# Re-partitioning of the PSUM banks among the transpose, pair-sum and top-MLP stages of a raw-Bass DLRM tower, with the matching waits on TensorE and ScalarE

A Trainium2 kernel in raw Bass, reviewed for correctness before it was run.

## The reference

~~~python
import numpy as np
import jax
import jax.numpy as jnp
def _softmax(x, axis=-1):
    return jax.nn.softmax(x, axis=axis)
def _gelu(x):
    return jax.nn.gelu(x, approximate=True)
def _silu(x):
    return jax.nn.silu(x)
def _sigmoid(x):
    return jax.nn.sigmoid(x)
def _layernorm(x, axis=-1, eps=1e-05):
    m = jnp.mean(x, axis=axis, keepdims=True)
    v = jnp.var(x, axis=axis, keepdims=True)
    return (x - m) / jnp.sqrt(v + eps)
def _scatter_add(tgt, idx, src, axis=0):
    return tgt.at[idx].add(src)
def _segment_sum(src, seg, n):
    return jax.ops.segment_sum(src, seg, n)
kernel_name = 'mk_dlrm_tower_d1_rec_r8_52ee7f'
def setup_inputs(seed: int=0):
    np.random.seed(seed)
    _w = jnp.asarray
    def _rec_inputs():
        import jax
        import jax.numpy as jnp
        _tk = jax.random.key(seed)
        dense_ctx = jax.random.normal(jax.random.fold_in(_tk, 190), (2048, 16), jnp.float32)
        ids = jnp.stack([jax.random.randint(jax.random.fold_in(_tk, 200 + f), (2048,), 0, v, jnp.int32) for f, v in enumerate([1000, 1000, 1250, 1250, 12500, 1000, 125000, 125000, 1000, 125000, 1000, 125000, 1250, 125000, 1250, 125000, 1000, 1000, 125000, 12500, 12500, 1250, 1000, 1250, 1250, 1250, 1250, 1250, 12500, 12500, 1250, 1000, 1250, 1000, 1000, 12500, 1000, 1000, 1000, 1250])], axis=1)
        tbl_0 = 0.05 * jax.random.normal(jax.random.fold_in(_tk, 500 + 0), (1000, 32), jnp.float32)
        tbl_1 = 0.05 * jax.random.normal(jax.random.fold_in(_tk, 500 + 1), (1000, 32), jnp.float32)
        tbl_2 = 0.05 * jax.random.normal(jax.random.fold_in(_tk, 500 + 2), (1250, 32), jnp.float32)
        tbl_3 = 0.05 * jax.random.normal(jax.random.fold_in(_tk, 500 + 3), (1250, 32), jnp.float32)
        tbl_4 = 0.05 * jax.random.normal(jax.random.fold_in(_tk, 500 + 4), (12500, 32), jnp.float32)
        tbl_5 = 0.05 * jax.random.normal(jax.random.fold_in(_tk, 500 + 5), (1000, 32), jnp.float32)
        tbl_6 = 0.05 * jax.random.normal(jax.random.fold_in(_tk, 500 + 6), (125000, 32), jnp.float32)
        tbl_7 = 0.05 * jax.random.normal(jax.random.fold_in(_tk, 500 + 7), (125000, 32), jnp.float32)
        tbl_8 = 0.05 * jax.random.normal(jax.random.fold_in(_tk, 500 + 8), (1000, 32), jnp.float32)
        tbl_9 = 0.05 * jax.random.normal(jax.random.fold_in(_tk, 500 + 9), (125000, 32), jnp.float32)
        tbl_10 = 0.05 * jax.random.normal(jax.random.fold_in(_tk, 500 + 10), (1000, 32), jnp.float32)
        tbl_11 = 0.05 * jax.random.normal(jax.random.fold_in(_tk, 500 + 11), (125000, 32), jnp.float32)
        tbl_12 = 0.05 * jax.random.normal(jax.random.fold_in(_tk, 500 + 12), (1250, 32), jnp.float32)
        tbl_13 = 0.05 * jax.random.normal(jax.random.fold_in(_tk, 500 + 13), (125000, 32), jnp.float32)
        tbl_14 = 0.05 * jax.random.normal(jax.random.fold_in(_tk, 500 + 14), (1250, 32), jnp.float32)
        tbl_15 = 0.05 * jax.random.normal(jax.random.fold_in(_tk, 500 + 15), (125000, 32), jnp.float32)
        tbl_16 = 0.05 * jax.random.normal(jax.random.fold_in(_tk, 500 + 16), (1000, 32), jnp.float32)
        tbl_17 = 0.05 * jax.random.normal(jax.random.fold_in(_tk, 500 + 17), (1000, 32), jnp.float32)
        tbl_18 = 0.05 * jax.random.normal(jax.random.fold_in(_tk, 500 + 18), (125000, 32), jnp.float32)
        tbl_19 = 0.05 * jax.random.normal(jax.random.fold_in(_tk, 500 + 19), (12500, 32), jnp.float32)
        tbl_20 = 0.05 * jax.random.normal(jax.random.fold_in(_tk, 500 + 20), (12500, 32), jnp.float32)
        tbl_21 = 0.05 * jax.random.normal(jax.random.fold_in(_tk, 500 + 21), (1250, 32), jnp.float32)
        tbl_22 = 0.05 * jax.random.normal(jax.random.fold_in(_tk, 500 + 22), (1000, 32), jnp.float32)
        tbl_23 = 0.05 * jax.random.normal(jax.random.fold_in(_tk, 500 + 23), (1250, 32), jnp.float32)
        tbl_24 = 0.05 * jax.random.normal(jax.random.fold_in(_tk, 500 + 24), (1250, 32), jnp.float32)
        tbl_25 = 0.05 * jax.random.normal(jax.random.fold_in(_tk, 500 + 25), (1250, 32), jnp.float32)
        tbl_26 = 0.05 * jax.random.normal(jax.random.fold_in(_tk, 500 + 26), (1250, 32), jnp.float32)
        tbl_27 = 0.05 * jax.random.normal(jax.random.fold_in(_tk, 500 + 27), (1250, 32), jnp.float32)
        tbl_28 = 0.05 * jax.random.normal(jax.random.fold_in(_tk, 500 + 28), (12500, 32), jnp.float32)
        tbl_29 = 0.05 * jax.random.normal(jax.random.fold_in(_tk, 500 + 29), (12500, 32), jnp.float32)
        tbl_30 = 0.05 * jax.random.normal(jax.random.fold_in(_tk, 500 + 30), (1250, 32), jnp.float32)
        tbl_31 = 0.05 * jax.random.normal(jax.random.fold_in(_tk, 500 + 31), (1000, 32), jnp.float32)
        tbl_32 = 0.05 * jax.random.normal(jax.random.fold_in(_tk, 500 + 32), (1250, 32), jnp.float32)
        tbl_33 = 0.05 * jax.random.normal(jax.random.fold_in(_tk, 500 + 33), (1000, 32), jnp.float32)
        tbl_34 = 0.05 * jax.random.normal(jax.random.fold_in(_tk, 500 + 34), (1000, 32), jnp.float32)
        tbl_35 = 0.05 * jax.random.normal(jax.random.fold_in(_tk, 500 + 35), (12500, 32), jnp.float32)
        tbl_36 = 0.05 * jax.random.normal(jax.random.fold_in(_tk, 500 + 36), (1000, 32), jnp.float32)
        tbl_37 = 0.05 * jax.random.normal(jax.random.fold_in(_tk, 500 + 37), (1000, 32), jnp.float32)
        tbl_38 = 0.05 * jax.random.normal(jax.random.fold_in(_tk, 500 + 38), (1000, 32), jnp.float32)
        tbl_39 = 0.05 * jax.random.normal(jax.random.fold_in(_tk, 500 + 39), (1250, 32), jnp.float32)
        _rk = jax.random.fold_in(_tk, 7)
        W_top1 = 0.0354441 * jax.random.normal(jax.random.fold_in(_tk, 801), (796, 512), jnp.float32)
        W_top2 = 0.0441942 * jax.random.normal(jax.random.fold_in(_tk, 802), (512, 256), jnp.float32)
        W_top3 = 0.0625 * jax.random.normal(jax.random.fold_in(_tk, 803), (256, 1), jnp.float32)
        b_top1 = jnp.zeros((512,), jnp.float32)
        b_top2 = jnp.zeros((256,), jnp.float32)
        return (dense_ctx, ids, tbl_0, tbl_1, tbl_2, tbl_3, tbl_4, tbl_5, tbl_6, tbl_7, tbl_8, tbl_9, tbl_10, tbl_11, tbl_12, tbl_13, tbl_14, tbl_15, tbl_16, tbl_17, tbl_18, tbl_19, tbl_20, tbl_21, tbl_22, tbl_23, tbl_24, tbl_25, tbl_26, tbl_27, tbl_28, tbl_29, tbl_30, tbl_31, tbl_32, tbl_33, tbl_34, tbl_35, tbl_36, tbl_37, tbl_38, tbl_39, W_top1, b_top1, W_top2, b_top2, W_top3)
    dense_ctx, ids, tbl_0, tbl_1, tbl_2, tbl_3, tbl_4, tbl_5, tbl_6, tbl_7, tbl_8, tbl_9, tbl_10, tbl_11, tbl_12, tbl_13, tbl_14, tbl_15, tbl_16, tbl_17, tbl_18, tbl_19, tbl_20, tbl_21, tbl_22, tbl_23, tbl_24, tbl_25, tbl_26, tbl_27, tbl_28, tbl_29, tbl_30, tbl_31, tbl_32, tbl_33, tbl_34, tbl_35, tbl_36, tbl_37, tbl_38, tbl_39, W_top1, b_top1, W_top2, b_top2, W_top3 = _rec_inputs()
    def _L0_rec_setup():
        import itertools
        import jax, jax.numpy as jnp
        import numpy as np
        B, F, D = (512, 40, 32)
        P = F * (F - 1) // 2
        def _pair_indices(num_fields):
            pairs = np.array(list(itertools.combinations(range(num_fields), 2)), dtype=np.int32)
            return (pairs[:, 0], pairs[:, 1])
        key = jax.random.key(seed)
        k1, k2 = jax.random.split(key)
        x = jax.random.normal(k1, (B, F, D), dtype=jnp.float32)
        W = jax.random.normal(k2, (P, D, D), dtype=jnp.float32) * 0.05
        return {'x': x, 'W': W}
    _L0_rec_all = _L0_rec_setup()
    _L0_rec_in = {k: v for k, v in _L0_rec_all.items() if k in ('W',)}
    del _L0_rec_all
    return {'dense_ctx': dense_ctx, 'ids': ids, 'tbl_0': tbl_0, 'tbl_1': tbl_1, 'tbl_2': tbl_2, 'tbl_3': tbl_3, 'tbl_4': tbl_4, 'tbl_5': tbl_5, 'tbl_6': tbl_6, 'tbl_7': tbl_7, 'tbl_8': tbl_8, 'tbl_9': tbl_9, 'tbl_10': tbl_10, 'tbl_11': tbl_11, 'tbl_12': tbl_12, 'tbl_13': tbl_13, 'tbl_14': tbl_14, 'tbl_15': tbl_15, 'tbl_16': tbl_16, 'tbl_17': tbl_17, 'tbl_18': tbl_18, 'tbl_19': tbl_19, 'tbl_20': tbl_20, 'tbl_21': tbl_21, 'tbl_22': tbl_22, 'tbl_23': tbl_23, 'tbl_24': tbl_24, 'tbl_25': tbl_25, 'tbl_26': tbl_26, 'tbl_27': tbl_27, 'tbl_28': tbl_28, 'tbl_29': tbl_29, 'tbl_30': tbl_30, 'tbl_31': tbl_31, 'tbl_32': tbl_32, 'tbl_33': tbl_33, 'tbl_34': tbl_34, 'tbl_35': tbl_35, 'tbl_36': tbl_36, 'tbl_37': tbl_37, 'tbl_38': tbl_38, 'tbl_39': tbl_39, 'W_top1': W_top1, 'b_top1': b_top1, 'W_top2': W_top2, 'b_top2': b_top2, 'W_top3': W_top3, 'L0_rec_W': _L0_rec_in['W']}
def reference(dense_ctx, ids, tbl_0, tbl_1, tbl_2, tbl_3, tbl_4, tbl_5, tbl_6, tbl_7, tbl_8, tbl_9, tbl_10, tbl_11, tbl_12, tbl_13, tbl_14, tbl_15, tbl_16, tbl_17, tbl_18, tbl_19, tbl_20, tbl_21, tbl_22, tbl_23, tbl_24, tbl_25, tbl_26, tbl_27, tbl_28, tbl_29, tbl_30, tbl_31, tbl_32, tbl_33, tbl_34, tbl_35, tbl_36, tbl_37, tbl_38, tbl_39, W_top1, b_top1, W_top2, b_top2, W_top3, L0_rec_W):
    import jax
    import jax.numpy as jnp
    def _L0_rec_ref(x, W):
        import itertools
        import jax, jax.numpy as jnp
        import numpy as np
        B, F, D = (512, 40, 32)
        P = F * (F - 1) // 2
        def _pair_indices(num_fields):
            pairs = np.array(list(itertools.combinations(range(num_fields), 2)), dtype=np.int32)
            return (pairs[:, 0], pairs[:, 1])
        fi, fj = _pair_indices(x.shape[1])
        S = W + jnp.swapaxes(W, 1, 2)
        xi = x[:, fi, :]
        xj = x[:, fj, :]
        out = jnp.einsum('bpd,pde,bpe->bp', xi, S, xj)
        return out
    e = jnp.stack([tbl_0[ids[:, 0]], tbl_1[ids[:, 1]], tbl_2[ids[:, 2]], tbl_3[ids[:, 3]], tbl_4[ids[:, 4]], tbl_5[ids[:, 5]], tbl_6[ids[:, 6]], tbl_7[ids[:, 7]], tbl_8[ids[:, 8]], tbl_9[ids[:, 9]], tbl_10[ids[:, 10]], tbl_11[ids[:, 11]], tbl_12[ids[:, 12]], tbl_13[ids[:, 13]], tbl_14[ids[:, 14]], tbl_15[ids[:, 15]], tbl_16[ids[:, 16]], tbl_17[ids[:, 17]], tbl_18[ids[:, 18]], tbl_19[ids[:, 19]], tbl_20[ids[:, 20]], tbl_21[ids[:, 21]], tbl_22[ids[:, 22]], tbl_23[ids[:, 23]], tbl_24[ids[:, 24]], tbl_25[ids[:, 25]], tbl_26[ids[:, 26]], tbl_27[ids[:, 27]], tbl_28[ids[:, 28]], tbl_29[ids[:, 29]], tbl_30[ids[:, 30]], tbl_31[ids[:, 31]], tbl_32[ids[:, 32]], tbl_33[ids[:, 33]], tbl_34[ids[:, 34]], tbl_35[ids[:, 35]], tbl_36[ids[:, 36]], tbl_37[ids[:, 37]], tbl_38[ids[:, 38]], tbl_39[ids[:, 39]]], axis=1)
    z = _L0_rec_ref(e, L0_rec_W)
    z = z.reshape(z.shape[0], -1)
    h = jnp.concatenate([z, dense_ctx], axis=1)
    h = jnp.maximum(h @ W_top1 + b_top1, 0.0)
    h = jnp.maximum(h @ W_top2 + b_top2, 0.0)
    y = h @ W_top3
    return y
_drawn_inputs = setup_inputs
def setup_inputs(seed=0):
    import zlib
    import numpy as np
    out = dict(_drawn_inputs(seed))
    spreads = {'b_top1': (0.0, 0.1), 'b_top2': (0.0, 0.1)}
    factors = {'tbl_0': 8.0,
     'tbl_1': 8.0,
     'tbl_2': 8.0,
     'tbl_3': 7.435,
     'tbl_4': 7.811,
     'tbl_5': 7.666,
     'tbl_6': 8.0,
     'tbl_7': 7.752,
     'tbl_8': 7.629,
     'tbl_9': 7.367,
     'tbl_10': 7.732,
     'tbl_11': 8.0,
     'tbl_12': 7.426,
     'tbl_13': 7.823,
     'tbl_14': 7.858,
     'tbl_15': 8.0,
     'tbl_16': 8.0,
     'tbl_17': 7.489,
     'tbl_18': 8.0,
     'tbl_19': 8.0,
     'tbl_20': 7.614,
     'tbl_21': 8.0,
     'tbl_22': 7.884,
     'tbl_23': 7.144,
     'tbl_24': 8.0,
     'tbl_25': 8.0,
     'tbl_26': 7.58,
     'tbl_27': 8.0,
     'tbl_28': 7.849,
     'tbl_29': 7.954,
     'tbl_30': 7.918,
     'tbl_31': 7.133,
     'tbl_32': 8.0,
     'tbl_33': 7.99,
     'tbl_34': 7.835,
     'tbl_35': 7.559,
     'tbl_36': 8.0,
     'tbl_37': 8.0,
     'tbl_38': 8.0,
     'tbl_39': 7.747}
    for name, (base, spread) in spreads.items():
        noise = np.random.default_rng([zlib.crc32(name.encode()), seed]).standard_normal(out[name].shape)
        drawn = base * np.exp(spread * noise) if base else spread * noise
        out[name] = jnp.asarray(drawn.astype(out[name].dtype))
    for name, factor in factors.items():
        out[name] = (out[name] * factor).astype(out[name].dtype)
    return out
~~~

## The kernel before

This version failed with a data race:

~~~text
PsumBankConflict: PSUM bank conflict (core 0): Activation READ(z_ps) and the earlier PE WRITE(z_ps) both use PSUM bank 6, partitions 0-31, and nothing orders them: the earlier instruction is PE instruction #76 and engine Activation is only synchronized with PE instructions through #64. Two engines may not access one 2048-byte PSUM bank within the same 32-partition quadrant at the same time, reads included and whether or not their bytes overlap (here partitions 0-127 on PE and 0-127 on Activation): the bank is one single-ported RAM per partition and the hardware does not arbitrate. On trn2 the NEFF runs to completion and NRT reports TRAINIUM_NC_ERROR_TYPE_PSUM_COLLISION (NRT_EXEC_COMPLETED_WITH_ERR, code 1004), a colliding read can return corrupted data and a colliding Activation or DVE write is mostly dropped; measured for every pairing of a PE write, an Activation read or write and a DVE read or write in one block, clean across quadrants and across banks. Order the two with a semaphore wait, or put them on different banks. (neuron-cc's scheduler fences such pairs, in a pass concourse does not run; Tile serializes the accesses to each PSUM bank.)
Prior Instruction I-2038 :  PE Matmult out=[dt.float32@z_ps_set+128:[[512, 128], [1, 128]]] in=[dt.float32@ident_set:[[128, 128], [1, 128]], dt.float32@products_set+4115:[[8192, 128], [32, 128]]] start_tensor_calc=False stop_tensor_calc=False tile_size=(128, 128) tile_position=(0, 0) 
[cut]
~~~

~~~python
import concourse.bass as bass
from concourse import mybir
from contextlib import ExitStack
F32 = mybir.dt.float32
F32R = mybir.dt.float32r
I32 = mybir.dt.int32
ALU = mybir.AluOpType
ACT = mybir.ActivationFunctionType
AX = mybir.AxisListType
def dlrm_tower_program(nc, ids, tables, pair_w, dense_t, w1, b1, w2, b2, w3, out):
    BATCH, FIELDS = ids.shape
    PAIRS, DIM, _ = pair_w.shape
    B = 128
    TILES = BATCH // B
    NDENSE = dense_t.shape[0]
    H1, H2 = w1.shape[1], w2.shape[1]
    M1, M2 = H1 // 128, H2 // 128
    row_start = [0]
    for i in range(FIELDS - 1):
        row_start.append(row_start[-1] + FIELDS - 1 - i)
    CH = 32
    BANK = 16
    CHUNKS = -(-PAIRS // CH)
    GRP = 128
    CPG = GRP // CH
    FULL = PAIRS // GRP
    REST = PAIRS - FULL * GRP
    GROUPS = FULL + 1
    E_DVE = 15
    SUMS = DIM - E_DVE + 1
    UNIT = 8
    UNITS = FIELDS // UNIT
    BATCHF = 4
    BATCHES = FIELDS // BATCHF
    def pieces(lo, hi, cut):
        at = lo
        while at < hi:
            i = max(r for r in range(FIELDS - 1) if row_start[r] <= at)
            end = min(hi, row_start[i + 1], (at // cut + 1) * cut)
            yield i, at, end
            at = end
    def chunk(c):
        return c * CH, min((c + 1) * CH, PAIRS)
    UNIT_SLOT = [0, 2, 6, 10, 14]
    BATCH_SLOT = [0, 1, 4, 5, 8, 9, 12, 13, 16, 17]
    TOP1_SLOT = 5
    TOP2_SLOT = 20
    TOP3_SLOT = 24
    part_len = [SUMS // 4 + (k < SUMS % 4) for k in range(4)]
    part_at = [sum(part_len[:k]) for k in range(5)]
    K1 = FULL + 1
    top1_steps = [(m, k) for m in range(M1) for k in range(K1)]
    top2_steps = [(m, k) for m in range(M2) for k in range(M1)]
    QUARTERS = 128 // DIM
    QP = PAIRS // QUARTERS
    PIECE = 39
    NPIECE = QP // PIECE
    PC = PIECE * DIM
    with ExitStack() as ctx:
        def sb(name, shape, dt=F32):
            return ctx.enter_context(nc.sbuf_tensor(name, shape, dt))
        def ps(name, shape):
            return ctx.enter_context(nc.psum_tensor(name, shape, F32))
        def sem(name):
            return ctx.enter_context(nc.semaphore(name))
        s_stack = sb("s_stack", [128, PAIRS * DIM], F32R)
        products = sb("products", [128, 2, GRP * DIM])
        products_rest = sb("products_rest", [128, REST * DIM])
        x_rows = [sb(f"x_rows{h}", [128, FIELDS * DIM]) for h in range(2)]
        x_split = sb("x_split", [128, 2, UNIT, 4, DIM], F32R)
        x_stack = sb("x_stack", [128, FIELDS, B], F32R)
        ids_sb = [sb(f"ids_sb{h}", [128, FIELDS], I32) for h in range(2)]
        partial = sb("partial", [128, 2, GRP])
        partial_rest = sb("partial_rest", [128, REST])
        z_t = sb("z_t", [128, 2, K1, B])
        h1_t = sb("h1_t", [128, M1, B])
        h2_t = sb("h2_t", [128, M2, B])
        y_row = sb("y_row", [1, 2, B])
        w1_sb = sb("w1_sb", [128, K1, H1])
        w2_sb = sb("w2_sb", [128, M1, H2])
        w3_sb = sb("w3_sb", [128, M2])
        b1_sb = sb("b1_sb", [128, M1])
        b2_sb = sb("b2_sb", [128, M2])
        ident = sb("ident", [128, 128])
        ident_r = sb("ident_r", [128, 128], F32R)
        room = products[:, :, :].rearrange("p a n -> p (a n)")
        w_in = [room[:, k * PC:(k + 1) * PC] for k in range(2)]
        s_sum = room[:, 2 * PC:3 * PC]
        s_hi = [room[:, (3 + k) * PC:(4 + k) * PC].bitcast(F32R) for k in range(2)]
        s_lo = room[:, 5 * PC:6 * PC].bitcast(F32R)
        prod_ps = [ps(f"prod_ps{k}", [128, CH * DIM]) for k in range(2)]
        xt_ps = [ps(f"xt_ps{k}", [128, BATCHF, B]) for k in range(2)]
        z_ps = ps("z_ps", [128, 4, B])
        top_ps = ps("top_ps", [128, 4, B])
        ids_loaded = [sem(f"ids_loaded{h}") for h in range(2)]
        x_gathered = [sem(f"x_gathered{h}") for h in range(2)]
        dense_loaded = [sem(f"dense_loaded{h}") for h in range(2)]
        w_loaded = [sem(f"w_loaded{k}") for k in range(2)]
        w_turned = sem("w_turned")
        s_summed = sem("s_summed")
        s_hi_made = sem("s_hi_made")
        s_lo_made = sem("s_lo_made")
        s_placed = sem("s_placed")
        s_placed_hi = [sem(f"s_placed_hi{k}") for k in range(2)]
        gathers_begun = sem("gathers_begun")
        ids_begun = sem("ids_begun")
        weights_loaded = sem("weights_loaded")
        ident_made = sem("ident_made")
        ident_r_made = sem("ident_r_made")
        hi_made = sem("hi_made")
        lo_made = sem("lo_made")
        split_made = sem("split_made")
        xt_made = sem("xt_made")
        x_stacked = sem("x_stacked")
        t_made = sem("t_made")
        multiplied = sem("multiplied")
        part_summed = sem("part_summed")
        z_summed = sem("z_summed")
        z_stored = sem("z_stored")
        l1_summed = sem("l1_summed")
        h1_stored = sem("h1_stored")
        l2_summed = sem("l2_summed")
        h2_stored = sem("h2_stored")
        y_summed = sem("y_summed")
        y_stored = sem("y_stored")
        y_written = sem("y_written")
        def after(it, h, per_tile, n):
            return it * (2 * per_tile) + (h * per_tile + n)
        def wait(engine, semaphore, value):
            if not isinstance(value, int) or value > 0:
                engine.wait_ge(semaphore, value)
        block = ctx.enter_context(nc.Block())
        @block.sync
        def _(sp):
            def place_lo(sp, k):
                sp.wait_ge(s_lo_made, k + 1)
                for q in range(QUARTERS):
                    at = (q * QP + k * PIECE) * DIM
                    for r in (2, 3):
                        sp.dma_start(s_stack[r * DIM:(r + 1) * DIM, at:at + PC].bitcast(F32),
                                     s_lo[q * DIM:(q + 1) * DIM, :].bitcast(F32)).then_inc(s_placed, 16)
            for h in range(2):
                sp.dma_start(ids_sb[h][:, :], ids[h * B:(h + 1) * B, :]).then_inc(ids_loaded[h], 16)
            w_view = pair_w.rearrange("(q p) d e -> q d p e", q=QUARTERS)
            for k in range(NPIECE):
                if k >= 2:
                    sp.wait_ge(s_summed, k - 1)
                for q in range(QUARTERS):
                    sp.dma_start(
                        w_in[k % 2][q * DIM:(q + 1) * DIM, :].rearrange("d (p e) -> d p e", e=DIM),
                        w_view[q, :, k * PIECE:(k + 1) * PIECE, :]).then_inc(w_loaded[k % 2], 16)
                if k >= 1:
                    place_lo(sp, k - 1)
            place_lo(sp, NPIECE - 1)
            def tile(it, h):
                row = it * (2 * B) + h * B
                if not isinstance(it, int):
                    row = sp.snap(row)
                    sp.wait_ge(x_gathered[h], it * (16 * FIELDS))
                    sp.sem_inc(ids_begun, 1)
                    sp.dma_start(ids_sb[h][:, :], ids[bass.ds(row, B), :]).then_inc(ids_loaded[h], 16)
                if not isinstance(it, int):
                    sp.wait_ge(l1_summed, after(it, h, M1, -M1))
                    sp.sem_inc(ids_begun, 1)
                sp.dma_start(z_t[REST:REST + NDENSE, h, FULL, :],
                             dense_t[:, bass.ds(row, B)]).then_inc(dense_loaded[h], 16)
            tile(0, 0)
            tile(0, 1)
            with sp.Fori(1, TILES // 2) as it:
                tile(it, 0)
                tile(it, 1)
        @block.gpsimd
        def _(pool):
            nc.gpsimd.memset(ident[:, :], 1.0).then_inc(ident_made, 1)
            pool.wait_ge(ident_made, 1)
            nc.gpsimd.affine_select(out=ident[:, :], in_=ident[:, :], compare_op=ALU.is_equal, fill=0.0,
                                    base=0, pattern=[[1, 128]], channel_multiplier=-1).then_inc(ident_made, 1)
            def tile(it, h):
                wait(pool, multiplied, after(it, h, CHUNKS, -CHUNKS))
                pool.wait_ge(ids_loaded[h], (it + 1) * 16)
                pool.sem_inc(gathers_begun, 1)
                for f in range(FIELDS):
                    pool.indirect_dma_start(
                        x_rows[h][:, f * DIM:(f + 1) * DIM], None, tables[f],
                        bass.IndirectOffsetOnAxis(ap=ids_sb[h][:, f:f + 1], axis=0)).then_inc(x_gathered[h], 16)
            tile(0, 0)
            tile(0, 1)
            with pool.Fori(1, TILES // 2) as it:
                tile(it, 0)
                tile(it, 1)
        @block.scalar
        def _(act):
            act.dma_start(w1_sb[:, 0:FULL, :],
                          w1[0:FULL * GRP, :].rearrange("(k p) n -> p k n", p=128)).then_inc(weights_loaded, 16)
            act.dma_start(w1_sb[0:REST + NDENSE, FULL, :], w1[FULL * GRP:, :]).then_inc(weights_loaded, 16)
            act.dma_start(w2_sb[:, :, :], w2.rearrange("(k p) n -> p k n", p=128)).then_inc(weights_loaded, 16)
            act.dma_start(w3_sb[:, :], w3[:, :]).then_inc(weights_loaded, 16)
            act.dma_start(b1_sb[:, :], b1[:, :]).then_inc(weights_loaded, 16)
            act.dma_start(b2_sb[:, :], b2[:, :]).then_inc(weights_loaded, 16)
            act.wait_ge(ident_made, 2)
            nc.scalar.activation(ident_r[:, :], ident[:, :], ACT.Copy).then_inc(ident_r_made, 1)
            for k in range(NPIECE):
                act.wait_ge(s_summed, k + 1)
                if k >= 2:
                    act.wait_ge(s_placed_hi[k % 2], (k // 2) * 16 * 2 * QUARTERS)
                    act.wait_ge(s_lo_made, k - 1)
                nc.scalar.activation(s_hi[k % 2], s_sum, ACT.Copy).then_inc(s_hi_made, 1)
                act.wait_ge(s_hi_made, k + 1)
                for q in range(QUARTERS):
                    at = (q * QP + k * PIECE) * DIM
                    for r in (0, 1):
                        act.dma_start(s_stack[r * DIM:(r + 1) * DIM, at:at + PC].bitcast(F32),
                                      s_hi[k % 2][q * DIM:(q + 1) * DIM, :].bitcast(F32)).then_inc(s_placed_hi[k % 2], 16)
            def field_view(h, u):
                return x_rows[h][:, u * UNIT * DIM:(u + 1) * UNIT * DIM].rearrange("p (f d) -> p f d", d=DIM)
            def split_unit(it, h, u):
                s = (UNITS * h + u) % 2
                if u == 0:
                    act.wait_ge(x_gathered[h], (it + 1) * (16 * FIELDS))
                wait(act, xt_made, after(it, h, BATCHES, 2 * (u - 1)))
                nc.scalar.activation(x_split[:, s, :, 0::2, :],
                                     field_view(h, u).unsqueeze(2).to_broadcast([128, UNIT, 2, DIM]),
                                     ACT.Copy).then_inc(hi_made, 1)
                act.wait_ge(lo_made, after(it, h, UNITS, u + 1))
                nc.scalar.activation(x_split[:, s, :, 3, :], x_split[:, s, :, 1, :],
                                     ACT.Copy).then_inc(split_made, 1)
            def stack_batch(it, h, b):
                act.wait_ge(xt_made, after(it, h, BATCHES, b + 1))
                nc.scalar.activation(x_stack[:, b * BATCHF:(b + 1) * BATCHF, :], xt_ps[b % 2][:, :, :],
                                     ACT.Copy).then_inc(x_stacked, 1)
            def store_z(it, h, g):
                act.wait_ge(z_summed, after(it, h, GROUPS, g + 1))
                if g == 0:
                    wait(act, l1_summed, after(it, h, M1, -M1))
                if g < FULL:
                    nc.scalar.activation(z_t[:, h, g, :], z_ps[:, g % 2, :], ACT.Copy).then_inc(z_stored, 1)
                else:
                    nc.scalar.activation(z_t[0:REST, h, g, :], z_ps[0:REST, 2, :], ACT.Copy).then_inc(z_stored, 1)
            def store_h1(it, h, m):
                act.wait_ge(l1_summed, after(it, h, M1, m + 1))
                nc.scalar.activation(h1_t[:, m, :], top_ps[:, m, :], ACT.Relu,
                                     bias=b1_sb[:, m:m + 1]).then_inc(h1_stored, 1)
            def store_h2(it, h, m):
                act.wait_ge(l2_summed, after(it, h, M2, m + 1))
                nc.scalar.activation(h2_t[:, m, :], top_ps[:, m, :], ACT.Relu,
                                     bias=b2_sb[:, m:m + 1]).then_inc(h2_stored, 1)
            def store_y(it, h, row):
                act.wait_ge(y_summed, after(it, h, 1, 1))
                wait(act, y_written, after(it, h, 16, -16))
                nc.scalar.activation(y_row[0:1, h, :], top_ps[0:1, 2, :], ACT.Copy).then_inc(y_stored, 1)
                act.wait_ge(y_stored, after(it, h, 1, 1))
                act.dma_start(out[bass.ds(row, B), :].rearrange("b o -> o b"),
                              y_row[0:1, h, :]).then_inc(y_written, 16)
            top1_end = [TOP1_SLOT + (K1 * (m + 1) - 1) // 2 for m in range(M1)]
            top2_end = [TOP2_SLOT + (M1 * (m + 1) - 1) // 2 for m in range(M2)]
            def tile(it, h, before):
                for s in range(CHUNKS):
                    if s in UNIT_SLOT:
                        split_unit(it, h, UNIT_SLOT.index(s))
                    if s in BATCH_SLOT:
                        stack_batch(it, h, BATCH_SLOT.index(s))
                    if before and s == 3:
                        store_z(*before[:2], FULL - 1)
                        store_z(*before[:2], FULL)
                    if s >= 8 and s % 4 == 0:
                        store_z(it, h, s // 4 - 2)
                    if before:
                        for m in range(M1):
                            if s == top1_end[m]:
                                if m == 0:
                                    act.wait_ge(weights_loaded, 16 * 6)
                                store_h1(*before[:2], m)
                        for m in range(M2):
                            if s == top2_end[m]:
                                store_h2(*before[:2], m)
                        if s == TOP3_SLOT:
                            store_y(*before)
            tile(0, 0, None)
            tile(0, 1, (0, 0, 0))
            with act.Fori(1, TILES // 2) as it:
                tile(it, 0, (it - 1, 1, it * (2 * B) - B))
                tile(it, 1, (it, 0, it * (2 * B)))
            last = TILES // 2 - 1
            store_z(last, 1, FULL - 1)
            store_z(last, 1, FULL)
            for m in range(M1):
                store_h1(last, 1, m)
            for m in range(M2):
                store_h2(last, 1, m)
            store_y(last, 1, BATCH - B)
            act.wait_ge(y_written, 16 * TILES)
        @block.vector
        def _(dve):
            for k in range(NPIECE):
                dve.wait_ge(w_loaded[k % 2], 16 * QUARTERS * (k // 2 + 1))
                if k >= 1:
                    dve.wait_ge(s_hi_made, k)
                    dve.wait_ge(s_lo_made, k)
                nc.vector.transpose(s_sum, w_in[k % 2]).then_inc(w_turned, 1)
                dve.wait_ge(w_turned, k + 1)
                nc.vector.tensor_tensor(s_sum, s_sum, w_in[k % 2], ALU.add).then_inc(s_summed, 1)
                dve.wait_ge(s_summed, k + 1)
                dve.wait_ge(s_hi_made, k + 1)
                if k >= 1:
                    dve.wait_ge(s_placed, k * 16 * 2 * QUARTERS)
                nc.vector.tensor_tensor(s_lo, s_sum, s_hi[k % 2].bitcast(F32), ALU.subtract).then_inc(s_lo_made, 1)
            def low_part(it, h, u):
                s = (UNITS * h + u) % 2
                if u == 0:
                    dve.wait_ge(x_gathered[h], (it + 1) * (16 * FIELDS))
                dve.wait_ge(hi_made, after(it, h, UNITS, u + 1))
                nc.vector.tensor_tensor(
                    x_split[:, s, :, 1, :],
                    x_rows[h][:, u * UNIT * DIM:(u + 1) * UNIT * DIM].rearrange("p (f d) -> p f d", d=DIM),
                    x_split[:, s, :, 0, :].bitcast(F32), ALU.subtract).then_inc(lo_made, 1)
            def multiply(it, h, c):
                lo, hi = chunk(c)
                g = c // CPG
                if c % CPG == 0 and g < FULL:
                    wait(dve, z_summed, after(it, h, GROUPS, g - 1 if g >= 2 else g - 2))
                if g == FULL:
                    wait(dve, z_summed, after(it, h, GROUPS, 0))
                dve.wait_ge(t_made, after(it, h, CHUNKS, c + 1))
                for i, a, b in pieces(lo, hi, CH):
                    j = i + 1 + a - row_start[i]
                    if g < FULL:
                        at = (a - g * GRP) * DIM
                        dst = products[:, g % 2, at:at + (b - a) * DIM]
                    else:
                        dst = products_rest[:, (a - lo) * DIM:(b - lo) * DIM]
                    last = nc.vector.tensor_tensor(
                        dst, prod_ps[(CHUNKS * h + c) % 2][:, (a - lo) * DIM:(b - lo) * DIM],
                        x_rows[h][:, j * DIM:(j + b - a) * DIM], ALU.mult)
                last.then_inc(multiplied, 1)
            def sum_part(it, h, g):
                dve.wait_ge(multiplied, after(it, h, CHUNKS, min(CPG * (g + 1), CHUNKS)))
                if g < FULL:
                    wait(dve, z_summed, after(it, h, GROUPS, g - 1 if g >= 2 else g - 2))
                    nc.vector.tensor_reduce(
                        partial[:, g % 2, :],
                        products[:, g % 2, :].rearrange("p (n e) -> p n e", e=DIM)[:, :, 0:E_DVE],
                        AX.X, ALU.add).then_inc(part_summed, 1)
                else:
                    nc.vector.tensor_reduce(
                        partial_rest[:, :], products_rest[:, :].rearrange("p (n e) -> p n e", e=DIM),
                        AX.X, ALU.add).then_inc(part_summed, 1)
            def tile(it, h, before):
                low_part(it, h, 0)
                if before:
                    sum_part(*before, FULL - 1)
                    sum_part(*before, FULL)
                for c in range(CHUNKS):
                    multiply(it, h, c)
                    if c in UNIT_SLOT[1:]:
                        low_part(it, h, UNIT_SLOT.index(c))
                    if c >= CPG and c % CPG == 0 and c // CPG <= FULL - 1:
                        sum_part(it, h, c // CPG - 1)
            tile(0, 0, None)
            tile(0, 1, (0, 0))
            with dve.Fori(1, TILES // 2) as it:
                tile(it, 0, (it - 1, 1))
                tile(it, 1, (it, 0))
            sum_part(TILES // 2 - 1, 1, FULL - 1)
            sum_part(TILES // 2 - 1, 1, FULL)
        @block.tensor
        def _(pe):
            def turn_batch(it, h, b):
                u = b * BATCHF // UNIT
                s = (UNITS * h + u) % 2
                pe.wait_ge(split_made, after(it, h, UNITS, u + 1))
                wait(pe, x_stacked, after(it, h, BATCHES, b - 1))
                for k in range(BATCHF):
                    f = (b * BATCHF + k) % UNIT
                    last = nc.tensor.matmul(xt_ps[b % 2][:, k, :],
                                            x_split[:, s, f, :, :].rearrange("p r d -> p (r d)"),
                                            ident_r[:, :], start=True, stop=True)
                last.then_inc(xt_made, 1)
            def row_products(it, h, c):
                lo, hi = chunk(c)
                wait(pe, multiplied, after(it, h, CHUNKS, c - 1))
                waited = -1
                for i, a, b in pieces(lo, hi, BANK):
                    if i // BATCHF > waited:
                        waited = i // BATCHF
                        pe.wait_ge(x_stacked, after(it, h, BATCHES, waited + 1))
                    last = nc.tensor.matmul(
                        prod_ps[(CHUNKS * h + c) % 2][:, (a - lo) * DIM:(b - lo) * DIM],
                        x_stack[:, i, :], s_stack[:, a * DIM:b * DIM], start=True, stop=True)
                last.then_inc(t_made, 1)
            def sum_group(it, h, g, part):
                if part == 0:
                    pe.wait_ge(multiplied, after(it, h, CHUNKS, CPG * (g + 1)))
                    wait(pe, z_stored, after(it, h, GROUPS, g - 1 if g >= 2 else g - 2))
                p = products[:, g % 2, :].rearrange("p (n e) -> p n e", e=DIM)
                for n in range(part_at[part], part_at[part + 1]):
                    if n < SUMS - 1:
                        lhs = p[:, :, E_DVE + n]
                    else:
                        pe.wait_ge(part_summed, after(it, h, GROUPS, g + 1))
                        lhs = partial[:, g % 2, :]
                    last = nc.tensor.matmul(z_ps[:, g % 2, :], lhs, ident[:, :],
                                            start=(n == 0), stop=(n == SUMS - 1))
                if part == 3:
                    last.then_inc(z_summed, 1)
            def sum_rest(it, h):
                pe.wait_ge(part_summed, after(it, h, GROUPS, GROUPS))
                wait(pe, z_stored, after(it, h, GROUPS, 0))
                nc.tensor.matmul(z_ps[0:REST, 2, :], partial_rest[:, :], ident[:, :],
                                 start=True, stop=True).then_inc(z_summed, 1)
            def layer1(it, h, step):
                m, k = top1_steps[step]
                if step == 0:
                    pe.wait_ge(weights_loaded, 16 * 6)
                    pe.wait_ge(dense_loaded[h], (it + 1) * 16)
                    pe.wait_ge(z_stored, after(it, h, GROUPS, GROUPS))
                    wait(pe, y_stored, after(it, h, 1, 0))
                rows = 128 if k < FULL else REST + NDENSE
                last = nc.tensor.matmul(top_ps[:, m, :], w1_sb[0:rows, k, m * 128:(m + 1) * 128],
                                        z_t[0:rows, h, k, :], start=(k == 0), stop=(k == K1 - 1))
                if k == K1 - 1:
                    last.then_inc(l1_summed, 1)
            def layer2(it, h, step):
                m, k = top2_steps[step]
                if step == 0:
                    pe.wait_ge(h1_stored, after(it, h, M1, M1))
                last = nc.tensor.matmul(top_ps[:, m, :], w2_sb[:, k, m * 128:(m + 1) * 128],
                                        h1_t[:, k, :], start=(k == 0), stop=(k == M1 - 1))
                if k == M1 - 1:
                    last.then_inc(l2_summed, 1)
            def layer3(it, h):
                pe.wait_ge(h2_stored, after(it, h, M2, M2))
                for k in range(M2):
                    last = nc.tensor.matmul(top_ps[0:1, 2, :], w3_sb[:, k:k + 1], h2_t[:, k, :],
                                            start=(k == 0), stop=(k == M2 - 1))
                last.then_inc(y_summed, 1)
            def tile(it, h, before):
                for s in range(CHUNKS):
                    if s in BATCH_SLOT:
                        turn_batch(it, h, BATCH_SLOT.index(s))
                    row_products(it, h, s)
                    if before and s < 4:
                        sum_group(*before, FULL - 1, s)
                    if before and s == 3:
                        sum_rest(*before)
                    if s >= 5:
                        sum_group(it, h, (s - 5) // 4, (s - 5) % 4)
                    if before:
                        for n in range(2 * (s - TOP1_SLOT), 2 * (s - TOP1_SLOT) + 2):
                            if 0 <= n < len(top1_steps):
                                layer1(*before, n)
                        for n in range(2 * (s - TOP2_SLOT), 2 * (s - TOP2_SLOT) + 2):
                            if 0 <= n < len(top2_steps):
                                layer2(*before, n)
                        if s == TOP3_SLOT:
                            layer3(*before)
            pe.wait_ge(ident_made, 2)
            pe.wait_ge(ident_r_made, 1)
            pe.wait_ge(s_placed, NPIECE * 16 * 2 * QUARTERS)
            pe.wait_ge(s_placed_hi[0], -(-NPIECE // 2) * 16 * 2 * QUARTERS)
            pe.wait_ge(s_placed_hi[1], (NPIECE // 2) * 16 * 2 * QUARTERS)
            tile(0, 0, None)
            tile(0, 1, (0, 0))
            with pe.Fori(1, TILES // 2) as it:
                tile(it, 0, (it - 1, 1))
                tile(it, 1, (it, 0))
            last_tile = (TILES // 2 - 1, 1)
            for part in range(4):
                sum_group(*last_tile, FULL - 1, part)
            sum_rest(*last_tile)
            for n in range(len(top1_steps)):
                layer1(*last_tile, n)
            for n in range(len(top2_steps)):
                layer2(*last_tile, n)
            layer3(*last_tile)
N_TABLES = 40
def kernel(**inputs):
    import numpy as _np
    import concourse.bacc as _bacc
    from concourse import mybir as _mybir
    from concourse.bass_utils import run_bass_kernel_spmd as _run
    nc = _bacc.Bacc("TRN2", target_bir_lowering=False, num_devices=1)
    arrays = {}
    def dram(name, a):
        a = _np.ascontiguousarray(a)
        arrays[name] = a
        return nc.dram_tensor(name, a.shape, _mybir.dt.from_np(a.dtype), kind="ExternalInput").ap()
    ids = dram("ids_dram", inputs["ids"])
    tables = [dram(f"tbl_{f}_dram", inputs[f"tbl_{f}"]) for f in range(N_TABLES)]
    pair_w = dram("pair_w_dram", inputs["L0_rec_W"])
    dense_t = dram("dense_t_dram", _np.asarray(inputs["dense_ctx"]).T)
    w1, w2 = (dram(f"{n}_dram", inputs[n]) for n in ("W_top1", "W_top2"))
    b1, b2, w3 = (dram(f"{n}_dram", _np.asarray(inputs[n]).reshape(-1, 128).T)
                  for n in ("b_top1", "b_top2", "W_top3"))
    out = nc.dram_tensor("out_0_dram", (ids.shape[0], 1), _mybir.dt.float32, kind="ExternalOutput").ap()
    dlrm_tower_program(nc, ids, tables, pair_w, dense_t, w1, b1, w2, b2, w3, out)
    r = _run(nc, [arrays], core_ids=[0])
    return r.results[0]["out_0_dram"]
~~~

## The change

The kernel streams 16 batch tiles through gather, hi/lo split, pairwise bilinear products, a mixed VectorE/TensorE sum and a three-layer MLP, all with hand-placed semaphores. The change keeps TensorE from writing a PSUM bank that ScalarE is reading. The pair sums get two banks that alternate by group, paid for by shrinking the transpose buffer to one bank. The top-MLP bank is now read only after a whole layer has been written, and the waits on both engines are adjusted to the new ownership.

~~~diff
--- before.py
+++ after.py
@@ -88,10 +88,10 @@
         s_sum = room[:, 2 * PC:3 * PC]
         s_hi = [room[:, (3 + k) * PC:(4 + k) * PC].bitcast(F32R) for k in range(2)]
         s_lo = room[:, 5 * PC:6 * PC].bitcast(F32R)
         prod_ps = [ps(f"prod_ps{k}", [128, CH * DIM]) for k in range(2)]
-        xt_ps = [ps(f"xt_ps{k}", [128, BATCHF, B]) for k in range(2)]
-        z_ps = ps("z_ps", [128, 4, B])
+        xt_ps = ps("xt_ps", [128, BATCHF, B])
+        z_ps = [ps(f"z_ps{k}", [128, 4, B]) for k in range(2)]
         top_ps = ps("top_ps", [128, 4, B])
         ids_loaded = [sem(f"ids_loaded{h}") for h in range(2)]
         x_gathered = [sem(f"x_gathered{h}") for h in range(2)]
         dense_loaded = [sem(f"dense_loaded{h}") for h in range(2)]
@@ -225,24 +225,24 @@
                 nc.scalar.activation(x_split[:, s, :, 3, :], x_split[:, s, :, 1, :],
                                      ACT.Copy).then_inc(split_made, 1)
             def stack_batch(it, h, b):
                 act.wait_ge(xt_made, after(it, h, BATCHES, b + 1))
-                nc.scalar.activation(x_stack[:, b * BATCHF:(b + 1) * BATCHF, :], xt_ps[b % 2][:, :, :],
+                nc.scalar.activation(x_stack[:, b * BATCHF:(b + 1) * BATCHF, :], xt_ps[:, :, :],
                                      ACT.Copy).then_inc(x_stacked, 1)
             def store_z(it, h, g):
                 act.wait_ge(z_summed, after(it, h, GROUPS, g + 1))
                 if g == 0:
                     wait(act, l1_summed, after(it, h, M1, -M1))
                 if g < FULL:
-                    nc.scalar.activation(z_t[:, h, g, :], z_ps[:, g % 2, :], ACT.Copy).then_inc(z_stored, 1)
+                    nc.scalar.activation(z_t[:, h, g, :], z_ps[g % 2][:, 0, :], ACT.Copy).then_inc(z_stored, 1)
                 else:
-                    nc.scalar.activation(z_t[0:REST, h, g, :], z_ps[0:REST, 2, :], ACT.Copy).then_inc(z_stored, 1)
+                    nc.scalar.activation(z_t[0:REST, h, g, :], z_ps[FULL % 2][0:REST, 0, :], ACT.Copy).then_inc(z_stored, 1)
             def store_h1(it, h, m):
-                act.wait_ge(l1_summed, after(it, h, M1, m + 1))
+                act.wait_ge(l1_summed, after(it, h, M1, M1))
                 nc.scalar.activation(h1_t[:, m, :], top_ps[:, m, :], ACT.Relu,
                                      bias=b1_sb[:, m:m + 1]).then_inc(h1_stored, 1)
             def store_h2(it, h, m):
-                act.wait_ge(l2_summed, after(it, h, M2, m + 1))
+                act.wait_ge(l2_summed, after(it, h, M2, M2))
                 nc.scalar.activation(h2_t[:, m, :], top_ps[:, m, :], ACT.Relu,
                                      bias=b2_sb[:, m:m + 1]).then_inc(h2_stored, 1)
             def store_y(it, h, row):
                 act.wait_ge(y_summed, after(it, h, 1, 1))
@@ -250,10 +250,10 @@
                 nc.scalar.activation(y_row[0:1, h, :], top_ps[0:1, 2, :], ACT.Copy).then_inc(y_stored, 1)
                 act.wait_ge(y_stored, after(it, h, 1, 1))
                 act.dma_start(out[bass.ds(row, B), :].rearrange("b o -> o b"),
                               y_row[0:1, h, :]).then_inc(y_written, 16)
-            top1_end = [TOP1_SLOT + (K1 * (m + 1) - 1) // 2 for m in range(M1)]
-            top2_end = [TOP2_SLOT + (M1 * (m + 1) - 1) // 2 for m in range(M2)]
+            top1_end = TOP1_SLOT + (K1 * M1 - 1) // 2
+            top2_end = TOP2_SLOT + (M1 * M2 - 1) // 2
             def tile(it, h, before):
                 for s in range(CHUNKS):
                     if s in UNIT_SLOT:
                         split_unit(it, h, UNIT_SLOT.index(s))
@@ -264,15 +264,14 @@
                         store_z(*before[:2], FULL)
                     if s >= 8 and s % 4 == 0:
                         store_z(it, h, s // 4 - 2)
                     if before:
-                        for m in range(M1):
-                            if s == top1_end[m]:
-                                if m == 0:
-                                    act.wait_ge(weights_loaded, 16 * 6)
+                        if s == top1_end:
+                            act.wait_ge(weights_loaded, 16 * 6)
+                            for m in range(M1):
                                 store_h1(*before[:2], m)
-                        for m in range(M2):
-                            if s == top2_end[m]:
+                        if s == top2_end:
+                            for m in range(M2):
                                 store_h2(*before[:2], m)
                         if s == TOP3_SLOT:
                             store_y(*before)
             tile(0, 0, None)
@@ -367,12 +366,12 @@
             def turn_batch(it, h, b):
                 u = b * BATCHF // UNIT
                 s = (UNITS * h + u) % 2
                 pe.wait_ge(split_made, after(it, h, UNITS, u + 1))
-                wait(pe, x_stacked, after(it, h, BATCHES, b - 1))
+                wait(pe, x_stacked, after(it, h, BATCHES, b))
                 for k in range(BATCHF):
                     f = (b * BATCHF + k) % UNIT
-                    last = nc.tensor.matmul(xt_ps[b % 2][:, k, :],
+                    last = nc.tensor.matmul(xt_ps[:, k, :],
                                             x_split[:, s, f, :, :].rearrange("p r d -> p (r d)"),
                                             ident_r[:, :], start=True, stop=True)
                 last.then_inc(xt_made, 1)
             def row_products(it, h, c):
@@ -389,24 +388,24 @@
                 last.then_inc(t_made, 1)
             def sum_group(it, h, g, part):
                 if part == 0:
                     pe.wait_ge(multiplied, after(it, h, CHUNKS, CPG * (g + 1)))
-                    wait(pe, z_stored, after(it, h, GROUPS, g - 1 if g >= 2 else g - 2))
+                    wait(pe, z_stored, after(it, h, GROUPS, g - 1 if g >= 2 else -g))
                 p = products[:, g % 2, :].rearrange("p (n e) -> p n e", e=DIM)
                 for n in range(part_at[part], part_at[part + 1]):
                     if n < SUMS - 1:
                         lhs = p[:, :, E_DVE + n]
                     else:
                         pe.wait_ge(part_summed, after(it, h, GROUPS, g + 1))
                         lhs = partial[:, g % 2, :]
-                    last = nc.tensor.matmul(z_ps[:, g % 2, :], lhs, ident[:, :],
+                    last = nc.tensor.matmul(z_ps[g % 2][:, 0, :], lhs, ident[:, :],
                                             start=(n == 0), stop=(n == SUMS - 1))
                 if part == 3:
                     last.then_inc(z_summed, 1)
             def sum_rest(it, h):
                 pe.wait_ge(part_summed, after(it, h, GROUPS, GROUPS))
-                wait(pe, z_stored, after(it, h, GROUPS, 0))
-                nc.tensor.matmul(z_ps[0:REST, 2, :], partial_rest[:, :], ident[:, :],
+                pe.wait_ge(z_stored, after(it, h, GROUPS, FULL - 1))
+                nc.tensor.matmul(z_ps[FULL % 2][0:REST, 0, :], partial_rest[:, :], ident[:, :],
                                  start=True, stop=True).then_inc(z_summed, 1)
             def layer1(it, h, step):
                 m, k = top1_steps[step]
                 if step == 0:
~~~

## The check

The check is the build for the chip, then a run in the instruction-level simulator with its race detector on. The run must end, and the outputs must be finite and agree with the reference within bounds. The ways it can end:

A. it passes
B. a data race: two accesses to the same memory (SBUF, PSUM or DRAM) that nothing orders, a PSUM bank conflict among them
C. a semaphore race: a wait that different increments can meet, or an increment or clear that is not ordered with a wait and can change what the wait sees
D. deadlock or hang: instructions wait on each other for ever, whether the build finds the cycle, the simulator stops, or the run times out
E. NaN or inf turns up in an output or on the way
F. wrong values: finite, but they differ from the reference by more than the check allows
G. a read of memory that was never written or still holds another tile's data, or an access out of bounds
H. the build refuses the kernel: no space, an operand or instruction that the hardware rules do not allow, or a check of the builder such as low-precision accumulation
I. the chip stops the program with an error

## The review, before the run

Sizes used: 25 chunks, GROUPS=7, FULL=6, REST=12, BATCHES=10, M1=4, M2=2, K1=7, 16 tiles.

**PSUM space.** `prod_ps` takes 2×2 banks, `xt_ps` 1, `z_ps` 2 and `top_ps` 1. That is exactly 8 banks, and every use of the old names has been converted.

**z_ps banks.** TensorE writes `z_ps[g % 2]` and ScalarE reads it in `store_z`.
- For g≥2, the wait `z_stored >= g-1` covers the read of group g-2.
- For g=0, `-g` gives 0, so all seven stores of the previous tile are done. This includes the rest group in bank 0.
- For g=1, the value -1 covers group 5 of the previous tile, the last user of bank 1.
- `sum_rest` writes bank 0 and waits for `FULL - 1` = 5 stores, which covers group 4.
- Groups occupy slots 5–8, 9–12, …, 21–24 and then 0–3 of the next tile, so no two accumulations are open in one bank.

**xt_ps bank.** `wait(pe, x_stacked, after(it, h, BATCHES, b))` requires every earlier batch to be copied out. `stack_batch` waits for `xt_made` b+1. The two engines alternate strictly, also across tiles.

**top_ps bank.**
- Both `store_h1` and `store_h2` now wait for the whole layer.
- `layer2` waits for four `h1_stored`, and `layer3` for two `h2_stored`.
- The next `layer1` waits for `y_stored` of every earlier tile. No read overlaps a write.

**prod_ps banks.** `multiplied >= c-1` leaves VectorE on one pair of banks while TensorE fills the other. This is unchanged.

**Deadlock.**
- TensorE slot 1 needs `stack_batch(0)` from ScalarE slot 0. Slot 5 needs batch 2 from slot 4, and slot 9 needs batch 4 from slot 8, where it precedes `store_z`.
- `sum_rest` at slot 3 needs `store_z(4)`, which is at ScalarE slot 24 of the tile before.
- `sum_group(0)` at slot 5 needs the slot-3 stores.
- `top1_end` = 5+27//2 = 18 matches the last `layer1` step. `top2_end` = 23 matches `layer2`, and `layer2` starts at slot 20, after the slot-18 stores.
- The epilogue follows the same order. No cycle was found.

**SBUF reuse.**
- `z_t` by half is guarded by `l1_summed` of tile t-2. `products` and `partial` are guarded by `z_summed`.
- `partial_rest` is covered by the g==FULL wait in `multiply`.
- `x_stack` is covered by `xt_made`, since TensorE issues the turn after the previous tile's products.
- `h1_t` and `h2_t` are covered by the new whole-layer waits and TensorE order.

**Values and uninitialised reads.** Column 0 of each `z_ps` bank is fully written before it is read. The rest group touches 12 partitions on both sides, and `layer1` reads only 28 rows of the last block. The 17 strided products plus one partial cover all 32 elements. The arithmetic is unchanged.

**DMA semaphores.** `w_loaded`, `s_placed_hi`, `ids_loaded`, `x_gathered` and `dense_loaded` are each split so that every wait needs everything issued so far.

The place that deserves the least trust is `wait(act, y_written, after(it, h, 16, -16))`. At tile 2 it waits for 16 while the stores of tiles 0 and 1 have both been issued on one semaphore, and nothing has waited for tile 0's. The Trainium skill's "DMA: Bandwidth & Descriptors" says completions on one queue are not FIFO and asks for one semaphore per in-flight slot. A strict detector could say that either store meets the wait, or that the `y_row` rewrite is unordered.

The two stores are a whole tile apart, and values are not at risk in the simulator. The change leaves this line alone. The `ids_begun` and `gathers_begun` increments around looped DMA waits suggest the loop's semaphores had been worked through before, but that is indirect evidence. This suspicion stays partly open, and the other suspicions close.

Chances: A 56%, B 10%, C 23%, D 4%, E 1%, F 2%, G 1%, H 2%, I 1%.

Forecast: A

## The result

The version failed with a semaphore race.

~~~text
SemaphoreRace: Activation (I-1159) waits for semaphore $136 y_written >= 16, which can be met by Activation (I-866) (incremented it to 16) and also by Activation (I-1029) (incremented it to 32): on hardware the wait may pass after either.
~~~

## The repair

A later version passed the same check. Against the failing version:

~~~diff
--- before.py
+++ after.py
@@ -123,7 +123,7 @@
         h2_stored = sem("h2_stored")
         y_summed = sem("y_summed")
         y_stored = sem("y_stored")
-        y_written = sem("y_written")
+        y_written = [sem(f"y_written{h}") for h in range(2)]
         def after(it, h, per_tile, n):
             return it * (2 * per_tile) + (h * per_tile + n)
         def wait(engine, semaphore, value):
@@ -246,11 +246,11 @@
                                      bias=b2_sb[:, m:m + 1]).then_inc(h2_stored, 1)
             def store_y(it, h, row):
                 act.wait_ge(y_summed, after(it, h, 1, 1))
-                wait(act, y_written, after(it, h, 16, -16))
+                wait(act, y_written[h], it * 16)
                 nc.scalar.activation(y_row[0:1, h, :], top_ps[0:1, 2, :], ACT.Copy).then_inc(y_stored, 1)
                 act.wait_ge(y_stored, after(it, h, 1, 1))
                 act.dma_start(out[bass.ds(row, B), :].rearrange("b o -> o b"),
-                              y_row[0:1, h, :]).then_inc(y_written, 16)
+                              y_row[0:1, h, :]).then_inc(y_written[h], 16)
             top1_end = TOP1_SLOT + (K1 * M1 - 1) // 2
             top2_end = TOP2_SLOT + (M1 * M2 - 1) // 2
             def tile(it, h, before):
@@ -287,7 +287,8 @@
             for m in range(M2):
                 store_h2(last, 1, m)
             store_y(last, 1, BATCH - B)
-            act.wait_ge(y_written, 16 * TILES)
+            for h in range(2):
+                act.wait_ge(y_written[h], 16 * (TILES // 2))
         @block.vector
         def _(dve):
             for k in range(NPIECE):
~~~

## Why

**The fault.** All output stores count on one semaphore, while the wait before each rewrite of `y_row` asks for one store fewer than have been issued. The lines are in `store_y`:

`wait(act, y_written, after(it, h, 16, -16))`

`act.dma_start(out[bass.ds(row, B), :].rearrange("b o -> o b"), y_row[0:1, h, :]).then_inc(y_written, 16)`

`after(it, h, 16, -16)` equals 32·it + 16·h − 16. Number the batch tiles t = 2·it + h. Before tile t is stored, t stores have been issued, worth 16·t, and the wait asks for 16·t − 16. `y_row` has two halves, so only the store of tile t−2 must be finished. The author's number would express this if stores finished in issue order.

**How the message arises.** In ScalarE's code order:

- Tile 0, stored inside `tile(0, 1, (0, 0, 0))`: the value is −16, `wait` emits nothing, and the store brings the count to 16.
- Tile 1, stored inside `tile(it, 0, ...)` in the trip it = 1: the value is 0, which holds nothing back. The second store is issued, for 32 in total.
- Tile 2, stored inside `tile(it, 1, (it, 0, ...))` in the same trip: the value is 32 − 16 = 16. Both stores have been issued, and ScalarE has waited for neither.

Either store's increment can therefore satisfy `>= 16`. The tool says the same: the wait "can be met by Activation (I-866) (incremented it to 16) and also by Activation (I-1029) (incremented it to 32)". The wait does not prove that tile 0's store has finished reading `y_row[0:1, 0, :]`, which the next activation overwrites. The arithmetic leaves the same slack of one store for every t ≥ 2.

**Why it appeared now.** The change does not touch these lines. The earlier run stopped in the very first tile. The reported matmul reads `products_set+4115`, which is buffer 1, element 15 + 4, so group 1, n = 4, in slot 9. TensorE's matmuls up to there are 24 for six turned batches, 29 for `row_products` (20 bank pieces plus 9 row boundaries), 18 for group 0 and 5 for group 1. That makes 76, the number in the message. `y_written` was never waited on in that run. Clearing the bank conflict let the run reach the loop.

**The repair.** `y_written` becomes a list with one semaphore per half. The store increments `y_written[h]` and the wait becomes `wait(act, y_written[h], it * 16)`.

For half h, exactly `it` stores have been issued before this point, so the threshold is the full count and only all of them can meet it. That wait passes before the next store of the half is issued, so at most one store per semaphore is in flight. This is a cure: the wait now names exactly the store that last read this half of `y_row`.

The final wait, `16 * TILES`, was sound, since it needed every increment. It becomes two waits of `16 * (TILES // 2)` only because the semaphore was split. No line of the repair is unrelated. The repair keeps the whole PSUM change and passes, so the check found no fault in that change.

**Not settled.** The run stopped at the semaphore, so nothing shows whether the `y_row` rewrite would also have been reported as a data race. Keeping one semaphore and waiting for all 16·t would also remove the ambiguity, at the cost of waiting for the latest store too (not run).

## On a chip

Harm is possible but was not observed (not run on a chip). The Trainium skill's "DMA: Bandwidth & Descriptors" says DMA completion is not FIFO per issuing engine and that increments from two in-flight DMAs on one semaphore can fill each other's count, so the wait could pass while the older store is still reading `y_row` and wrong outputs could be written. By the code, more than a whole tile of work lies between a store and the rewrite of the half it reads, so that store would have to be very late.

## The review in hindsight

The review named the line, the numbers and the rule: "At tile 2 it waits for 16 while the stores of tiles 0 and 1 have both been issued on one semaphore, and nothing has waited for tile 0's." It even foresaw that a detector "could say that either store meets the wait". It still forecast A and gave C 23%.

Two steps went wrong. One was to take comfort from "The change leaves this line alone", which is true, backed by the `ids_begun` and `gathers_begun` increments as signs that the loop's semaphores "had been worked through before". The review itself called this indirect evidence. The first error message gives no such support from the run before: counting matmuls to PE instruction #76 puts its stop in slot 9 of the first tile, so that run never reached a `y_written` wait.

The other was to weigh "values are not at risk in the simulator" against a semaphore race; no run shows that sentence to be false. On a chip, the distance between the stores bears on values. The semaphore race reported here asks whether different increments can meet a wait. The review had already stated the deciding test for the other DMA semaphores, "every wait needs everything issued so far". `y_written` fails it, with 16 waited for and 32 issued, and that was enough to choose C.

## What to carry to other kernels

For each DMA semaphore, compare the wait's threshold with the total of all increments that can have been issued, by any engine, before it passes. If the threshold is smaller and nothing has waited for the earlier DMAs, different completions can meet it, however far apart they are in time. A buffer with two halves wants one completion semaphore per half. When a fix clears an early failure, work out how far the failing run had got, because that run did not test the unchanged code beyond that point.
